# A change to a kernel

A Trainium2 kernel in raw Bass. Each change is traced through the code before it is run; then its result is given, and at the end why.

## The inputs

From the reference program:

~~~python
kernel_name = 'mk_metaformer_d2_conv_nchw1024_r4_6d2b71'
~~~

The reference program's inputs, by name, type and shape:

~~~text
x: float32 [16, 256, 16, 16]
L0_conv_conv_w: float32 [8, 8]
L0_conv_conv_b: float32 [8]
L0_conv_gn_w: float32 [8]
L0_conv_gn_b: float32 [8]
L0_ffn_gate_w: float32 [8, 256]
L0_ffn_w1: float32 [8, 512, 256]
L0_ffn_w2: float32 [8, 256, 512]
L0_ffn_w3: float32 [8, 512, 256]
L1_conv_weight: float32 [256, 256]
L1_conv_bias: float32 [256, 1]
L1_ffn_gate_w: float32 [256, 8]
L1_ffn_gate_b: float32 [8]
L1_ffn_w1: float32 [8, 256, 1024]
L1_ffn_b1: float32 [8, 1024]
L1_ffn_w2: float32 [8, 1024, 256]
L1_ffn_b2: float32 [8, 256]
~~~

## The kernel

This version passes the check below. Parts that the changes do not touch are left out, as marked.

~~~python
from contextlib import ExitStack
import concourse.bass as bass
from concourse import mybir
ALU = mybir.AluOpType
ACT = mybir.ActivationFunctionType
AX = mybir.AxisListType
F32 = mybir.dt.float32
F16 = mybir.dt.float16
I32 = mybir.dt.int32
U32 = mybir.dt.uint32
P = 128
NB, C, HW = 16, 256, 16
L = HW * HW
KC = C // P
HB = NB // 2
UT = L // P
NT = NB * UT
CG = 8
NG = P // CG
E = 8
FH = (512, 1024)
TILE = 256
TILES = (2 * NB * L + E * TILE) // TILE
GROUPS = TILES * TILE // P
XSCALE = 1024.0
BIG = 2.0 ** 14
def bass_metaformer(nc, x, conv_w, conv_b, gn_w, gn_b, gate0, w1, w2, w3, weight, bias,
                    gate1, gate1_b, v1, b1, v2, b2, out):
    ctx = ExitStack()
    with ctx:
        def sb(name, shape, dt=F32):
            return ctx.enter_context(nc.sbuf_tensor(name, shape, dt))
        def sem(name):
            return ctx.enter_context(nc.semaphore(name))
        def sem2(name):
            return [sem(f"{name}_{j}") for j in range(2)]
        rows_x = [nc.dram_tensor(f"rows_x{f}", (NT * P, 2 * C), F16, kind="Internal").ap() for f in range(2)]
        split_v = nc.dram_tensor("split_v", (E, P, 8 * FH[1]), F16, kind="Internal").ap()
        rows_y = [nc.dram_tensor(f"rows_y{f}", ((2 * NT + 2) * P, C), F32, kind="Internal").ap() for f in range(2)]
        bank = [ctx.enter_context(nc.psum_tensor(f"bank{n}", [P, 512], F32)) for n in range(8)]
# ... lines 41 to 45 left out
        region = sb("region", [P, 8192])
        wreg = sb("wreg", [P, 32768])
        line = region[:, 0:2048].rearrange("p (r k b l) -> p r k b l", r=2, k=KC, b=NB)
        sig = region[:, 2048:4096].rearrange("p (r k b l) -> p r k b l", r=2, k=KC, b=NB)
        rows = region[:, :].bitcast(F16).rearrange("p (t c) -> p t c", t=NT)
        gate_act = region[:, 0:2048].rearrange("p (h n) -> p h n", h=4)
        hid_hi = region[:, 2048:3072].bitcast(F16).rearrange("p (c n) -> p c n", n=TILE)
        hid_lo = region[:, 3072:4096].bitcast(F16).rearrange("p (c n) -> p c n", n=TILE)
        hid = region[:, 5120:6144].rearrange("p (h n) -> p h n", h=2)
        b2_all = region[:, 5632:7680].rearrange("p (e c) -> p e c", e=E)
        x_rows = region[:, 4096:4608].bitcast(F16).rearrange("p (g c) -> p g c", g=2)
        y_rows = region[:, 4608:5120].rearrange("p (g c) -> p g c", g=2)
        g = wreg[:, 0:8192].rearrange("p (k n) -> p k n", k=KC)
        gated = wreg[:, 8192:24576].rearrange("p (r k n) -> p r k n", r=2, k=KC)
        x_in = wreg[:, 16384:24576].rearrange("p (b k n) -> p b k n", b=NB, k=KC)
        w1_s = wreg[:, 0:8192].bitcast(F16).rearrange("p (e k s n) -> p e k s n", e=E, k=KC, s=2)
        w3_s = wreg[:, 8192:16384].bitcast(F16).rearrange("p (e k s n) -> p e k s n", e=E, k=KC, s=2)
        w2_s = wreg[:, 16384:24576].bitcast(F16).rearrange("p (e c s n) -> p e c s n", e=E, c=4, s=2)
        stage0 = wreg[:, 24576:30720].rearrange("p (j m n) -> p j m n", j=2, m=3)
        PIECES = 32
        piece_in = wreg[:, 24576:26624].rearrange("p (j m n) -> p j m n", j=2, m=2)
        piece_out = wreg[:, 26624:28672].bitcast(F16).rearrange("p (j m s n) -> p j m s n", j=2, m=2, s=2)
        sum_in = wreg[:, 30720:32256].rearrange("p (j n) -> p j n", j=3)
        v_s = wreg[:, 0:8192].bitcast(F16).rearrange("p (j q m s n) -> p j q m s n", j=2, q=4, m=2, s=2)
        mix = region[:, 5120:6144].rearrange("p (j r k n) -> p j r k n", j=2, r=2, k=KC)
        sig_mix = region[:, 6144:7168].rearrange("p (j k n) -> p j k n", j=2, k=KC)
        own = iter((region[:, a:b] for a, b in [(7168 + 64 * n, 7232 + 64 * n) for n in range(7)]))
        four = lambda v: v.rearrange("p (r k b) -> p r k b", r=2, k=KC)
        coef, a_gn, b_gn, soft, shift = (four(next(own)) for _ in range(5))
        ends = next(own)[:, 0:KC * NB].rearrange("p (k b) -> p k b", k=KC)
        soft_in = next(own)
        soft_t = region[0:64, 7616:7872].rearrange("p (a n) -> p a n", a=2)
        soft_s = region[0:64, 7872:7904].rearrange("p (a n) -> p a n", a=2)
        in_group = region[:, 7904:8032]
        conv_bd = region[:, 8032:8160]
        xn = sb("xn", [P, 2, UT, C])
        xt = sb("xt", [P, 2, KC, L])
        ident = sb("ident", [P, P])
        ident16 = sb("ident16", [P, P], F16)
        ones16 = sb("ones16", [P, 2], F16)
        small8 = region[0:CG, 8176:8176 + CG + 3]
        repeat8 = region[0:CG, 5120:5120 + P]
# ... lines 88 to 92 left out
        st_gn = xt[:, 0].rearrange("p k n -> p (k n)")[:, 0:384].rearrange("p (n s) -> p n s", s=6)
        x_cols = xt[:].rearrange("p j k n -> p (j k n)").bitcast(F16).rearrange(
            "p (j r s k n) -> p j r s k n", j=2, r=2, s=2, k=KC)
        conv1_nat = xn[:, 0].rearrange("p a c -> p (a c)").rearrange("p (q i) -> p q i", q=KC)
        gate0_nat = xt[0:E, 1].rearrange("p k n -> p (k n)")[:, 0:C]
        b1_nat = xt[0:64, 1].rearrange("p k n -> p (k n)")[:, C:C + P]
        gath0 = [[xn[:, 0], xn[:, 1], xt[:, 0], xt[:, 1]],
                 [wreg[:, 14336 + 512 * n:14848 + 512 * n].rearrange("p (a c) -> p a c", a=2) for n in range(4)]]
        gath1 = [wreg[:, 512 * n:512 * n + 512].rearrange("p (a c) -> p a c", a=2) for n in range(4)]
        quart = [v[:, j, h] for v in (xn, xt) for j in range(2) for h in range(2)]
        ex, hot1, hot2, eq, slot_f, incl, tot = (q.rearrange("p (t e) -> p t e", e=E) for q in quart[1:])
        hots16 = quart[0][:, 0:NT * E // 2].bitcast(F16).rearrange("p (t e) -> p t e", e=E)
        xn_all, xt_all = (v.rearrange("p j a c -> p (j a c)") for v in (xn[:], xt[:]))
        hot_lane = xn_all[:, 0:8 * P // 2].bitcast(F16).rearrange("p (b n) -> p b n", n=P)
        by_choice = lambda v: v.rearrange("p (k t) -> p k t", k=2)
        slot_i, lane_i, group_i = (by_choice(xn_all[:, 512 + 64 * q:576 + 64 * q].bitcast(U32)) for q in range(3))
        lane_f, group_f = (by_choice(xn_all[:, 512 + 64 * q:576 + 64 * q]) for q in range(2))
        id_f = by_choice(xt_all[:, 960:1024])
        hot_group = xt_all[:, 0:8 * GROUPS].bitcast(F16).rearrange("p (b v n) -> p b v n", v=2, n=GROUPS)
        hot_one = xt_all[:, 8 * GROUPS:12 * GROUPS].bitcast(F16).rearrange("p (b n) -> p b n", n=GROUPS)
        pad_f, sum_f, to_f = (xn_all[:, 704 + GROUPS * q:704 + GROUPS * (q + 1)] for q in range(3))
        conv1_wt = sb("conv1_wt", [P, KC, C])
# ... lines 115 to 123 left out
        moves = routed[:, 0:2 * GROUPS + 4].bitcast(U32).rearrange("p (g m) -> p g m", m=2)
        before16 = routed[:, 2 * GROUPS + 4:2 * GROUPS + 4 + P // 2].bitcast(F16)
        bias_rows = routed
        fetch_now, put_now = sb("fetch_now", [P, 2], U32), sb("put_now", [P, 2], U32)
        first_rows = sb("first_rows", [P, 2], U32)
        count16 = sb("count16", [P, P], F16)
        lane = sb("lane", [P, 3])
        b1_t = sb("b1_t", [P, E, 8])
        sum_piece = wreg[:, 32256:32256 + 2 * PIECES].rearrange("p (m q) -> p m q", m=2)
        own1 = iter(wreg[:, 32320 + 24 * n:32344 + 24 * n] for n in range(6))
        by_expert = lambda name: [sb(name, [P, E, 3]), next(own1).rearrange("p (e m) -> p e m", m=3)]
        peak, peak_all, pw, inv, scl = (by_expert(name) for name in ("peak", "peak_all", "pw", "inv", "scl"))
# ... lines 136 to 139 left out
        mean_gn, var_gn, rstd_gn = (wide[:, 256 + 64 * q:320 + 64 * q] for q in range(3))
        step = sem("vector_step")
        consts = sem("consts")
        params = sem("params")
        x_loaded = [sem(f"x_loaded_{q}") for q in range(4)]
        x_turned, x_copied = sem2("x_turned"), sem2("x_copied")
        stats = sem("stats")
        var_ready, sd_ready = sem("var_ready"), sem("sd_ready")
        norm_order = {0: 1, 4: 2, 1: 3, 2: 4, 3: 5}
        xn_ready, xn_turned, xt_ready, xt_used = sem2("xn_ready"), sem2("xn_turned"), sem2("xt_ready"), sem2("xt_used")
        bd_ready, lines_ready, gates_psum, sig_ready = sem("bd_ready"), sem("lines_ready"), sem("gates_psum"), sem("sig_ready")
        signed, pool_mid, gated_by_pool = sem("signed"), sem("pool_mid"), sem("gated_by_pool")
        gated_mid, gn_stats = sem("gated_mid"), sem("gn_stats")
        logit_ready, logit_turned, logit_sub, logit_exp = sem("logit_ready"), sem("logit_turned"), sem("logit_sub"), sem("logit_exp")
        soft_ready, soft_turned, shift_ready, shift_psum = sem("soft_ready"), sem("soft_turned"), sem("shift_ready"), sem("shift_psum")
        mix_ready, mix_psum, mix_sig, mix_out = sem2("mix_ready"), sem2("mix_psum"), sem2("mix_sig"), sem2("mix_out")
        mix_turned, mix_added = sem2("mix_turned"), sem2("mix_added")
        fin_turned, fin_copied, fin_stored = sem2("fin_turned"), sem2("fin_copied"), sem2("fin_stored")
        def pairs(eng, body, first=0):
            body(first)
            with eng.Fori(first + 1, HB) as i:
                body(i)
        def image_rows(v):
            return v.rearrange("p (b h w) -> p b h w", b=NB, h=HW)
        def gate_by_rows(eng, r, k):
            gates = sig[:, r, k, :, 0:HW].unsqueeze(3).to_broadcast([P, NB, HW, HW])
            return eng.tensor_tensor(image_rows(gated[:, r, k, :]), image_rows(g[:, k, :]), gates, ALU.mult)
        def gate_by_columns(eng, r, k):
            gates = sig[:, r, k, :, HW:2 * HW].unsqueeze(2).to_broadcast([P, NB, HW, HW])
            o = image_rows(gated[:, r, k, :])
            return eng.tensor_tensor(o, o, gates, ALU.mult)
        def free(eng, semaphore, count):
            if not isinstance(count, int) or count > 0:
                eng.wait_ge(semaphore, count)
        scratch = wreg[:, 32256:32768]
        nat_loaded, nat_turned, nat_copied, bias_loaded = sem("nat_loaded"), sem("nat_turned"), sem("nat_copied"), sem("bias_loaded")
        small_psum, small_ready = sem("small_psum"), sem("small_ready")
        gates_loaded = sem("gates_loaded")
        two = lambda name: [sem(f"{name}{f}") for f in range(2)]
        rows_hi, rows_ready = sem2("rows_hi"), sem2("rows_ready")
        logits_kept, exp_in, exp_out = sem2("logits_kept"), two("exp_in"), two("exp_out")
        hots_ready, counts_psum, moves_ready, rows_stored = two("hots_ready"), two("counts_psum"), two("moves_ready"), two("rows_stored")
        listed, list_taken = sem("listed"), sem("list_taken")
        fetches_copied, puts_copied = two("fetches_copied"), two("puts_copied")
        ids_listed = sem("ids_listed")
        y_used = [sem(f"y_used_{n}") for n in range(4)]
        y_gathered = [[sem(f"y_gathered_{n}") for n in range(4)], x_loaded]
        y_half = two("y_half")
        peak_ready, peak_spread = sem("peak_ready"), two("peak_spread")
        scan0_loaded = sem2("scan0_loaded")
        piece_loaded, piece_hi, piece_lo, piece_stored = sem("piece_loaded"), sem("piece_hi"), sem("piece_lo"), sem("piece_stored")
        sum_loaded, summed, peak1_ready = [sem(f"sum_loaded{j}") for j in range(3)], sem("summed"), sem("peak1_ready")
        v_loaded = sem2("v_loaded")
        stage_loaded = sem2("stage_loaded")
        w_scale, w_turned, w_hi, w_lo = two("w_scale"), sem("w_turned"), sem("w_hi"), sem("w_lo")
        before_again = sem("before_again")
        fac_ready = two("fac_ready")
        xr_loaded, xc_ready = ([two(f"{name}{r}_") for r in range(2)] for name in ("xr_loaded", "xc_ready"))
        z_ready, silu_done, hid_ready, hi_ready, lo_ready = two("z_ready"), two("silu_done"), sem("hid_ready"), two("hi_ready"), two("lo_ready")
        y_ready, y_copied, y_free = two("y_ready"), two("y_copied"), two("y_free")
        bias_added, conv_added = sem2("bias_added"), sem2("conv_added")
        block = ctx.enter_context(nc.Block())
        @block.sync
        def _(sp):
            for q in range(4):
                sp.dma_start(x_in[:, 4 * q:4 * q + 4].rearrange("p b k n -> p (b k) n"),
                             x[4 * q:4 * q + 4].rearrange("b (k p) l -> p (b k) l", p=P)).then_inc(x_loaded[q], 16)
            sp.dma_start(conv1_nat, weight.rearrange("(q p) i -> p q i", p=P)).then_inc(nat_loaded, 16)
            sp.dma_start(gate0_nat, gate0).then_inc(nat_loaded, 16)
            sp.dma_start(b1_nat, b1.rearrange("e (c n) -> (e c) n", n=P)).then_inc(nat_loaded, 16)
            sp.dma_start(small8[:, 0:CG], conv_w.rearrange("o i -> i o"), allow_slow_non_contiguous=True).then_inc(params, 16)
            for c, v in enumerate((conv_b, gn_w, gn_b)):
                sp.dma_start(small8[:, CG + c:CG + c + 1], v.rearrange("(c a) -> c a", a=1)).then_inc(params, 16)
            sp.dma_start(gate_w[:, 1], gate1.rearrange("(k p) e -> p k e", p=P)).then_inc(gates_loaded, 16)
            def load_stage0(e, j, loaded):
                for m, w in enumerate((w1, w3)):
                    sp.dma_start(stage0[:, j, m].rearrange("p (c d) -> p c d", c=4),
                                 w[bass.ds(e, 1)].rearrange("a (c p) d -> p (a c) d", p=P)).then_inc(loaded[j], 16)
                sp.dma_start(stage0[:, j, 2].rearrange("p (c h) -> p c h", c=KC),
                             w2[bass.ds(e, 1)].rearrange("a (c p) h -> p (a c) h", p=P)).then_inc(loaded[j], 16)
            v1_rows, v2_rows = v1.rearrange("e (k p) f -> (e k) p f", p=P), v2.rearrange("e (q c p) d -> (e q) p c d", c=2, p=P)
            def load_half(to, m, n):
                if m == 0:
                    return sp.dma_start(to, v1_rows[bass.ds(n // 2, 1), :, bass.ds(n % 2 * 512, 512)].rearrange("a p f -> p (a f)"))
                return sp.dma_start(to.rearrange("p (c d) -> p c d", c=2), v2_rows[bass.ds(n, 1)].rearrange("a p c d -> p (a c) d"))
            def store_rows(f, i):
                for j in range(2):
                    sp.wait_ge(rows_ready[j], HB * f + i + 1)
                sp.dma_start(rows_x[f][bass.ds(i * 4 * P, 4 * P)].rearrange("(t p) c -> p t c", p=P),
                             rows[:, bass.ds(4 * i, 4), :]).then_inc(rows_stored[f], 16)
            def load_outputs(f, i, side=0):
                by_token = rows_y[f][0:2 * NT * P].rearrange("(k t p) c -> p k t c", k=2, p=P)
                for q in range(4):
                    free(sp, y_used[q], HB * f + i - (1 - f))
                    sp.dma_start((gath0[side], gath1)[f][q],
                                 by_token[:, :, bass.ds(4 * i + q, 1), :].rearrange("p k t c -> p (k t) c")
                                 ).then_inc(y_gathered[side][q], 16)
            for j in range(2):
                load_stage0(j, j, scan0_loaded)
            for n in range(2 * PIECES):
                free(sp, summed, n - 2)
                load_half(sum_in[:, n % 3], n % 2, n // 2).then_inc(sum_loaded[n % 3], 16)
            with sp.Fori(0, HB // 2 - 1) as h:
                for j in range(2):
                    store_rows(0, 2 * h + j)
                    sp.wait_ge(peak_ready, 2 * h + j + 1)
                    load_stage0(2 * h + j + 2, j, scan0_loaded)
            for j in range(2):
                store_rows(0, HB - 2 + j)
                sp.wait_ge(peak_ready, E - 1 + j)
                load_stage0(j, j, stage_loaded)
            with sp.Fori(1, E // 2) as i:
                for j in range(2):
                    sp.wait_ge(w_turned, 6 * (2 * i + j - 1))
                    load_stage0(2 * i + j, j, stage_loaded)
            def turn_rows(f, n):
                for r in range(2):
                    sp.wait_ge(xr_loaded[r][f], 16 * (n + 1))
                    to = x_cols[:, bass.ds(n % 2, 1), r].rearrange("p j s k n -> p (j s k) n")
                    sp.dma_start_transpose(to, x_rows[:, r]).then_inc(xc_ready[r][f], 16)
            def load_piece(n):
                slot, piece = (n, n) if isinstance(n, int) else (n % 2, n % PIECES)
                for m in range(2):
                    load_half(piece_in[:, bass.ds(slot, 1), m].rearrange("p j n -> p (j n)"), m, piece).then_inc(piece_loaded, 16)
            def store_piece(n):
                sp.dma_start(split_v[bass.ds(n % PIECES // 4, 1), :, bass.ds(n % 4 * (2 * FH[1]), 2 * FH[1])].rearrange("a p n -> p (a n)"),
                             piece_out[:, bass.ds(n % 2, 1)].rearrange("p j m s n -> p (j m s n)")).then_inc(piece_stored, 16)
            def load_v(e):
                for q in range(4):
                    sp.dma_start(v_s[:, e % 2, q].rearrange("p m s n -> p (m s n)"),
                                 split_v[e, :, q * 2 * FH[1]:(q + 1) * 2 * FH[1]]).then_inc(v_loaded[e % 2], 16)
            def turn_tiles(f):
                sp.wait_ge(moves_ready[f], 1)
                edges = [sp.value_load(bounds[0:1, e:e + 1], min_val=0, max_val=TILES) for e in range(E + 1)]
                turn_rows(f, 0)
                turn_rows(f, 1)
                if f == 0:
                    sp.wait_ge(w_turned, 6 * E)
                    load_piece(0)
                for e in range(E):
                    with sp.Fori(edges[e], edges[e + 1]) as n:
                        sp.wait_ge(z_ready[f], 4 * n + 4)
                        turn_rows(f, n + 2)
                        if f == 0:
                            with sp.Fori(n, n + 1) as m:
                                sp.wait_ge(piece_loaded, 32 * m + 32)
                            load_piece(n + 1)
                            split = sp.snap(n + 1)
                            sp.wait_ge(piece_lo, split)
                            store_piece(n)
                    if f == 1 and e < E - 2:
                        with sp.Fori(edges[e + 1], edges[e + 1] + 1) as m:
                            sp.wait_ge(y_ready[1], m)
                        load_v(e + 2)
                return edges[E]
            total = turn_tiles(0)
            for waited, each, more in ((piece_loaded, 32, 32), (piece_stored, 16, 0), (xc_ready[0][0], 16, 32),
                                       (xc_ready[1][0], 16, 32), (y_free[0], 32, 16)):
                with sp.Fori(total, total + 1) as m:
                    sp.wait_ge(waited, each * m + more)
            sp.dma_start(bias_rows[:], bias.rearrange("c a -> (c a)").partition_broadcast(P)).then_inc(bias_loaded, 16)
            for i in range(HB):
                load_outputs(0, i, i % 2)
            for e in range(2):
                load_v(e)
            with sp.Fori(0, HB) as i:
                store_rows(1, i)
            total = turn_tiles(1)
            for r in range(2):
                sp.wait_ge(xc_ready[r][1], 16 * total + 32)
            sp.wait_ge(y_free[1], 32 * total + 16)
            pairs(sp, lambda i: load_outputs(1, i))
        CONSTS = 17
        @block.gpsimd
        def _(pool):
            ones, wide_i = scratch[:, 0:P], scratch[:, 2 * P:3 * P].bitcast(I32)
            nc.gpsimd.memset(ones, 1.0).then_inc(consts, 1)
# ... lines 317 to 354 left out
            def fetch(f, r, row_list):
                nc.gpsimd.indirect_dma_start(x_rows[:, r, :], None, rows_x[f],
                                             bass.IndirectOffsetOnAxis(ap=row_list, axis=0)
                                             ).then_inc(xr_loaded[r][f], 16)
            def after(n, waits):
                with pool.Fori(n, n + 1) as m:
                    waits(m)
            def spread_peaks(f):
                nc.gpsimd.partition_all_reduce(peak_all[f][:].rearrange("p e m -> p (e m)"), peak[f][:].rearrange("p e m -> p (e m)"),
                                               P, bass.bass_isa.ReduceOp.max).then_inc(peak_spread[f], 1)
            def feed_experts(f):
# ... lines 366 to 377 left out
                def put(n):
                    pool.wait_ge(y_free[f], 32 * n + 16)
                    nc.gpsimd.tensor_copy(put_now[:], moves[:, bass.ds(2 * n, 2), 1]).then_inc(puts_copied[f], 1)
                    def may_put(m):
                        pool.wait_ge(puts_copied[f], m + 1)
                        pool.wait_ge(y_copied[f], m + 1)
                    after(n, may_put)
                    for g_ in range(2):
                        nc.gpsimd.indirect_dma_start(rows_y[f], bass.IndirectOffsetOnAxis(ap=put_now[:, g_:g_ + 1], axis=0),
                                                     y_rows[:, g_, :], None).then_inc(y_free[f], 16)
                def fetch_next(n):
                    if not isinstance(n, int):
                        for r in range(2):
                            pool.wait_ge(xr_loaded[r][f], 16 * n + 16)
                    nc.gpsimd.tensor_copy(fetch_now[:], moves[:, bass.ds(2 * n, 2), 0]).then_inc(fetches_copied[f], 1)
                    after(n, lambda m: pool.wait_ge(fetches_copied[f], m + 1))
                    for r in range(2):
                        after(n, lambda m: pool.wait_ge(xc_ready[r][f], 16 * m + 16))
                        fetch(f, r, fetch_now[:, r:r + 1])
                fetch_next(0)
                with pool.Fori(0, total) as n:
                    fetch_next(n + 1)
                    put(n)
                def all_done(m):
                    for r in range(2):
                        pool.wait_ge(xr_loaded[r][f], 16 * m + 48)
                    pool.wait_ge(y_free[f], 32 * m + 48)
                after(total - 1, all_done)
            def add_bias(i):
                for j in range(2):
                    pool.wait_ge(xn_ready[j], HB * 2 + i + 1)
                    t = tok[:, bass.ds(4 * i + 2 * j, UT), :]
                    nc.gpsimd.tensor_tensor(t, t, bias_rows[:].unsqueeze(1).to_broadcast([P, UT, C]), ALU.add
                                            ).then_inc(bias_added[j], 1)
            for f in range(2):
                feed_experts(f)
                if f == 0:
                    pool.wait_ge(bias_loaded, 16)
                    with pool.Fori(0, HB) as i:
                        add_bias(i)
                    for j in range(2):
# ... lines 419 to 422 left out
        def _(pe):
            def norm_turn(s, i, j):
                pe.wait_ge(xn_ready[j], HB * s + i + 1)
                free(pe, xt_ready[j], HB * s + i)
                to = turn[j][:].rearrange("p (k n) -> p k n", k=KC)
                for k in range(KC):
                    for h in range(UT):
                        last = pe.transpose(to[:, k, h * P:(h + 1) * P], xn[:, j, h, k * P:(k + 1) * P], ident[:])
                last.then_inc(xn_turned[j], 1)
            def turn_images(i):
                for j in range(2):
                    pe.wait_ge(x_loaded[i // 2], 16)
                    free(pe, x_copied[j], i)
                    to = turn[j][:].rearrange("p (h c) -> p h c", h=UT)
                    for h in range(UT):
                        for k in range(KC):
                            last = pe.transpose(to[:, h, k * P:(k + 1) * P], x_in[:, 2 * i + j, k, h * P:(h + 1) * P], ident[:])
                    last.then_inc(x_turned[j], 1)
# ... lines 441 to 452 left out
            def turn_normed(i):
                for j in range(2):
                    norm_turn(0, i, j)
# ... lines 456 to 469 left out
            def mix_sums(i, j):
                pe.wait_ge(mix_ready[j], i + 1)
                free(pe, mix_sig[j], i)
                for k in range(KC):
                    for r in range(2):
                        u = 2 * i + j
                        last = pe.matmul(zb[j][:, k * L:(k + 1) * L], mix[:, j, r, k], gated[:, r, k, u * L:(u + 1) * L],
                                         start=(r == 0), stop=(r == 1))
                last.then_inc(mix_psum[j], 1)
            def turn_gated(i, j):
                pe.wait_ge(mix_out[j], i + 1)
                free(pe, mix_added[j], i)
                to = turn[j][:].rearrange("p (h c) -> p h c", h=UT)
                for h in range(UT):
                    for k in range(KC):
                        last = pe.transpose(to[:, h, k * P:(k + 1) * P], sig_mix[:, j, k, h * P:(h + 1) * P], ident[:])
                last.then_inc(mix_turned[j], 1)
# ... lines 487 to 493 left out
            def router(f, i, j):
                pe.wait_ge(xt_ready[j], HB * (2 * f + 1) + i + 1)
                free(pe, logits_kept[j], HB * f + i)
                for h in range(UT):
                    for k in range(KC):
                        last = pe.matmul(zb[j][:, h * E:(h + 1) * E], xt[:, j, k, h * P:(h + 1) * P],
                                         gate_w[:, f, k], start=(k == 0), stop=(k == KC - 1))
                last.then_inc(xt_used[j], 1)
            def routing(f):
                def units(i):
                    for j in range(2):
                        norm_turn(2 * f + 1, i, j)
                    for j in range(2):
                        router(f, i, j)
# ... lines 508 to 514 left out
                def lists(i, start=False, stop=False):
                    for b in range(8):
                        pe.wait_ge(ids_listed, 8 * HB * f + 8 * i + b + 1)
                        pe.matmul(yb[:, 0:2 * GROUPS], hot_lane[:, b], hot_group[:, b].rearrange("p v n -> p (v n)"),
                                  start=start and b == 0, stop=stop and b == 7).then_inc(list_taken, 1)
                lists(0, start=True)
                with pe.Fori(1, HB - 1) as i:
                    lists(i)
                lists(HB - 1, stop=True)
# ... lines 524 to 542 left out
            PARTS = ((0, 0), (0, 1), (1, 0))
# ... lines 544 to 576 left out
            def experts(f, edges):
# ... lines 578 to 581 left out
                for e in range(E):
                    if f == 1:
                        pe.wait_ge(v_loaded[e % 2], 64 * (e // 2 + 1))
                    with pe.Fori(edges[e], edges[e + 1]) as n:
                        for r in range(2):
                            pe.wait_ge(xc_ready[r][f], 16 * n + 16)
                        for h in range(halves):
                            up(f, e, h, n % 2)
# ... lines 590 to 599 left out
            def mix_channels(i, j):
                pe.wait_ge(xt_ready[j], HB * 2 + i + 1)
                free(pe, conv_added[j], i)
                for h in range(UT):
                    for k in range(KC):
                        last = pe.matmul(zb[j][:, h * C:(h + 1) * C], xt[:, j, k, h * P:(h + 1) * P], conv1_wt[:, k],
                                         start=(k == 0), stop=(k == KC - 1))
                last.then_inc(xt_used[j], 1)
            def turn_ahead(i):
                for j in range(2):
                    mix_channels(i, j)
                    norm_turn(2, i + 1, j)
            for j in range(2):
                norm_turn(2, 0, j)
            turn_ahead(0)
            with pe.Fori(1, HB - 1) as i:
                turn_ahead(i)
            for j in range(2):
# ... lines 618 to 621 left out
            def turn_result(i):
                for j in range(2):
                    for h in range(UT):
                        pe.wait_ge(y_used[2 * j + h], HB + i + 1)
                    free(pe, fin_copied[j], i)
                    to = turn[j][:].rearrange("p (k n) -> p k n", k=KC)
                    for k in range(KC):
                        for h in range(UT):
                            last = pe.transpose(to[:, k, h * P:(h + 1) * P], xn[:, j, h, k * P:(k + 1) * P], ident[:])
                    last.then_inc(fin_turned[j], 1)
            pairs(pe, turn_result)
        @block.scalar
        def _(act):
            def deviation(s):
                act.wait_ge(var_ready, norm_order[s])
                r, v = (rstd[:], var[:]) if s < 4 else (rstd_gn, var_gn)
                act.activation(r, v, ACT.Sqrt).then_inc(sd_ready, 1)
            def copy_images(i):
                for j in range(2):
                    act.wait_ge(x_turned[j], i + 1)
                    act.activation(tok[:, bass.ds(4 * i + 2 * j, UT), :].rearrange("p h c -> p (h c)"),
                                   turn[j][:], ACT.Copy).then_inc(x_copied[j], 1)
# ... lines 644 to 650 left out
            deviation(0)
            with act.Fori(0, HB) as i:
                for j in range(2):
                    act.wait_ge(xn_turned[j], i + 1)
# ... lines 655 to 657 left out
            def sum_pieces(first, end):
                for n in range(first, end):
                    act.wait_ge(sum_loaded[n % 3], 16 * (n // 3 + 1))
                    act.activation(sum_in[:, n % 3], sum_in[:, n % 3], ACT.Abs, accum_out=sum_piece[:, n % 2, n // 2:n // 2 + 1]
                                   ).then_inc(summed, 1)
# ... lines 663 to 673 left out
            def mix_gates(i):
                for j in range(2):
                    act.wait_ge(mix_psum[j], i + 1)
                    free(act, mix_turned[j], i)
                    for k in range(KC):
                        last = act.activation(sig_mix[:, j, k], zb[j][:, k * L:(k + 1) * L], ACT.Sigmoid,
                                              bias=shift[:, 1, k, bass.ds(2 * i + j, 1)])
                    last.then_inc(mix_sig[j], 1)
            pairs(act, mix_gates)
            def to_columns(s, i, j):
                act.wait_ge(xn_turned[j], HB * s + i + 1)
                free(act, xt_used[j], HB * (s - 1) + i)
                act.activation(xt[:, j].rearrange("p k n -> p (k n)"), turn[j][:], ACT.Copy).then_inc(xt_ready[j], 1)
            def route(f):
                deviation(2 * f + 1)
                def units(i):
                    for j in range(2):
                        act.wait_ge(xn_ready[j], HB * (2 * f + 1) + i + 1)
                        act.activation(rows[:, bass.ds(4 * i + 2 * j, UT), 0:C], xn[:, j], ACT.Copy, scale=XSCALE
                                       ).then_inc(rows_hi[j], 1)
                        to_columns(2 * f + 1, i, j)
                pairs(act, units)
                act.wait_ge(exp_in[f], 1)
                act.activation(ex, logits, ACT.Exp).then_inc(exp_out[f], 1)
                with act.Fori(0, HB) as i:
                    for b in range(8):
                        act.wait_ge(listed, 8 * HB * f + 8 * i + b + 1)
                        if b % 2 == 0:
                            act.activation(hot_group[:, b, 0], hot_one[:, b], ACT.Copy, scale=lane[:, 0:1])
                        act.activation(hot_group[:, b, 1], hot_one[:, b], ACT.Copy,
                                       scale=id_f[:, b % 2, bass.ds(4 * i + b // 2, 1)]).then_inc(ids_listed, 1)
            def split_hi(n):
                with act.Fori(n, n + 1) as m:
                    act.wait_ge(piece_loaded, 32 * m + 32)
                with act.Fori(n, n + 1) as m:
                    act.wait_ge(piece_stored, 16 * m)
                for m in range(2):
                    act.activation(piece_out[:, bass.ds(n % 2, 1), m, 0].rearrange("p j n -> p (j n)"),
                                   piece_in[:, bass.ds(n % 2, 1), m].rearrange("p j n -> p (j n)"), ACT.Copy,
                                   scale=scl[1][:, bass.ds(n % PIECES // 4, 1), m:m + 1].rearrange("p a b -> p (a b)")
                                   ).then_inc(piece_hi, 1)
            def experts(f, edges):
                halves = FH[f] // (2 * P)
                act.wait_ge(fac_ready[f], 1)
                for e in range(E):
                    with act.Fori(edges[e], edges[e + 1]) as n:
                        for h in range(halves):
                            if f == 0:
                                for c in (2 * h, 2 * h + 1):
                                    act.wait_ge(z_ready[0], 2 * halves * n + c + 1)
                                    act.activation(gate_act[:, h, (c % 2) * TILE:(c % 2 + 1) * TILE], zb[c][:, 0:TILE], ACT.Silu,
                                                   scale=fac[f][:, 0, e:e + 1]).then_inc(silu_done[f], 1)
                                for c in (2 * h, 2 * h + 1):
                                    act.wait_ge(hid_ready, 2 * halves * n + c + 1)
                                    act.activation(hid_hi[:, c], hid[:, h, (c % 2) * TILE:(c % 2 + 1) * TILE], ACT.Copy
                                                   ).then_inc(hi_ready[f], 1)
                            else:
                                act.wait_ge(z_ready[1], halves * n + h + 1)
# ... lines 732 to 755 left out
            deviation(2)
            with act.Fori(0, HB) as i:
                for j in range(2):
                    to_columns(2, i, j)
            route(1)
            experts(1, [edge(e) for e in range(E + 1)])
            def store_result(i):
                for j in range(2):
                    act.wait_ge(fin_turned[j], i + 1)
                    free(act, fin_stored[j], 16 * i)
                    act.activation(xt[:, j].rearrange("p k n -> p (k n)"), turn[j][:], ACT.Copy).then_inc(fin_copied[j], 1)
                for j in range(2):
                    act.wait_ge(fin_copied[j], i + 1)
                    act.dma_start(out[bass.ds(2 * i + j, 1)].rearrange("a (k p) l -> p (a k) l", p=P), xt[:, j]
                                  ).then_inc(fin_stored[j], 16)
# ... lines 771 to 774 left out
        def _(dve):
            done = [0]
            def chain(ins):
                done[0] += 1
                ins.then_inc(step, 1)
                dve.wait_ge(step, done[0])
# ... lines 781 to 796 left out
            def tile_stats(s, i, j):
                for h in range(UT):
                    t = 4 * i + 2 * j + h
                    dve.bn_stats(st[:, bass.ds(t, 1), :].rearrange("p a b -> p (a b)"),
                                 tok[:, bass.ds(t, 1), :].rearrange("p a b -> p (a b)")).then_inc(stats, 1)
            def norm(s, i, j):
                if s % 2:
                    free(dve, rows_ready[j], HB * (s // 2) + i)
                free(dve, xn_turned[j], HB * s + i)
                for h in range(UT):
                    t = 4 * i + 2 * j + h
                    last = dve.tensor_scalar(xn[:, j, h], tok[:, bass.ds(t, 1), :].rearrange("p a b -> p (a b)"),
                                             mean[:, bass.ds(t, 1)], rstd[:, bass.ds(t, 1)], ALU.subtract, ALU.mult)
                last.then_inc(xn_ready[j], 1)
            with dve.Fori(0, HB) as i:
                for j in range(2):
                    dve.wait_ge(x_copied[j], i + 1)
# ... lines 814 to 816 left out
            def norm_units(i):
                for j in range(2):
                    norm(0, i, j)
# ... lines 820 to 836 left out
            def channel_stats(r, k):
                for b in range(NB):
                    dve.bn_stats(st_gn[:, (r * KC + k) * NB + b, :], gated[:, r, k, b * L:(b + 1) * L]).then_inc(gn_stats, 1)
            def maxima(k):
                return dve.tensor_reduce(ends[:, k], gated[:, 1, k, :].rearrange("p (b n) -> p b n", b=NB), AX.X, ALU.max)
# ... lines 842 to 891 left out
            def masks(i, j):
                free(dve, mix_psum[j], i)
                for r in range(2):
                    for k in range(KC):
                        last = dve.tensor_scalar(mix[:, j, r, k], in_group[:], coef[:, r, k, bass.ds(2 * i + j, 1)],
                                                 None, ALU.mult)
                last.then_inc(mix_ready[j], 1)
            masks(0, 0)
            masks(0, 1)
            def gate_units(i, more):
                for j in range(2):
                    dve.wait_ge(mix_sig[j], i + 1)
                    dve.tensor_tensor(sig_mix[:, j], sig_mix[:, j], g[:, :, bass.ds((2 * i + j) * L, L)],
                                      ALU.mult).then_inc(mix_out[j], 1)
                    if more:
                        masks(i + 1, j)
                for j in range(2):
# ... lines 909 to 911 left out
                for j in range(2):
                    dve.wait_ge(mix_added[j], i + 1)
                    tile_stats(1, i, j)
            with dve.Fori(0, HB - 1) as i:
                gate_units(i, True)
            gate_units(HB - 1, False)
            dve.wait_ge(stats, NT * 2)
            def scan0_peaks(e, j):
                dve.wait_ge(scan0_loaded[j], 24 * (e - j) + 48)
                dve.tensor_reduce(peak[0][:, bass.ds(e, 1), :].rearrange("p a m -> p (a m)"), stage0[:, j], AX.X, ALU.max,
                                  apply_absolute_value=True).then_inc(peak_ready, 1)
            def route(f):
                s = 2 * f + 1
                deviations(s, C, 1e-5)
                def keep_logits(i):
                    for j in range(2):
                        dve.wait_ge(xt_used[j], HB * (s - 1) + i + 1)
                        dve.tensor_copy(logits[:, bass.ds(4 * i + 2 * j, UT), :],
                                        zb[j][:, 0:UT * E].rearrange("p (t e) -> p t e", e=E)).then_inc(logits_kept[j], 1)
                def units(i, i_odd, before=None):
                    for j in range(2):
                        norm(s, i, j)
                    if f == 0:
                        scan0_peaks(i, i_odd)
                    if before is not None:
                        keep_logits(before)
                    for j in range(2):
                        dve.wait_ge(rows_hi[j], HB * f + i + 1)
                        at = rows[:, bass.ds(4 * i + 2 * j, UT), :]
                        dve.scalar_tensor_tensor(at[:, :, C:2 * C], xn[:, j], XSCALE, at[:, :, 0:C], ALU.mult, ALU.subtract
                                                 ).then_inc(rows_ready[j], 1)
                units(0, 0)
                units(1, 1, before=0)
                with dve.Fori(1, HB // 2) as h:
                    for j in range(2):
                        units(2 * h + j, j, before=2 * h + j - 1)
# ... lines 948 to 1012 left out
                def lists(i):
                    for b in range(8):
                        q, k = divmod(b, 2)
                        at = lambda v: v[:, k, bass.ds(4 * i + q, 1)]
                        if f or not isinstance(i, int):
                            dve.wait_ge(list_taken, 8 * HB * f + 8 * i + b - 7)
                        dve.tensor_scalar(hot_lane[:, b], count16[:], at(lane_f), None, ALU.is_equal)
                        if b % 2:
                            dve.tensor_scalar(hot_group[:, b, 0], count16[:, 0:GROUPS], at(group_f), lane[:, 0:1],
                                              ALU.is_equal, ALU.mult)
                        dve.tensor_scalar(hot_one[:, b], count16[:, 0:GROUPS], at(group_f), None, ALU.is_equal).then_inc(listed, 1)
# ... lines 1024 to 1034 left out
                chain(dve.tensor_scalar(moves[:, 0:GROUPS - 2, 0], moves[:, 2:GROUPS, 1], NT * P - 1, None, ALU.bitwise_and))
                chain(dve.memset(moves[:, GROUPS - 2:GROUPS + 2, 0], 0))
                dve.tensor_scalar(first_rows[:], moves[:, 0:2, 1], NT * P - 1, None, ALU.bitwise_and).then_inc(moves_ready[f], 1)
            def scales(f):
                at = lambda v: v[f][:].rearrange("p e m -> p (e m)")
                dve.wait_ge(peak_spread[f], 1)
                chain(dve.tensor_scalar(at(pw).bitcast(U32), at(peak_all).bitcast(U32), 0x7F800000, None, ALU.bitwise_and))
                chain(dve.tensor_scalar(at(pw), at(pw), 2.0 ** -40, None, ALU.max))
                chain(dve.reciprocal(at(inv), at(pw)))
                dve.tensor_scalar(at(scl), at(inv), BIG, None, ALU.mult).then_inc(w_scale[f], 1)
                dve.wait_ge(w_scale[f], 1)
            def peaks1():
                dve.wait_ge(summed, 2 * PIECES)
                dve.tensor_reduce(peak[1][:, :, 2], b1_t[:], AX.X, ALU.max, apply_absolute_value=True)
                dve.tensor_reduce(peak[1][:, :, 0:2].rearrange("p e m -> p m e"),
                                  sum_piece.rearrange("p m (e q) -> p m e q", e=E), AX.X, ALU.max).then_inc(peak1_ready, 1)
            def split_lo(n):
                with dve.Fori(n, n + 1) as m:
                    dve.wait_ge(piece_hi, 2 * m + 2)
                for m in range(2):
                    hi, lo = (piece_out[:, bass.ds(n % 2, 1), m, s_].rearrange("p j n -> p (j n)") for s_ in range(2))
                    last = dve.scalar_tensor_tensor(lo, piece_in[:, bass.ds(n % 2, 1), m].rearrange("p j n -> p (j n)"),
                                                    scl[1][:, bass.ds(n % PIECES // 4, 1), m:m + 1].rearrange("p a b -> p (a b)"),
                                                    hi, ALU.mult, ALU.subtract)
                last.then_inc(piece_lo, 1)
            def lows0(e):
                for q in range(6):
                    m, k = divmod(q, 2)
                    dve.wait_ge(w_hi, 6 * e + q + 1)
                    if m < 2:
                        to, hi = ((w1_s, w3_s)[m][:, e, k, s_, :] for s_ in (1, 0))
                        src = zb[q][:]
                    else:
                        to, hi = (w2_s[:, e, 2 * k:2 * k + 2, s_, :] for s_ in (1, 0))
                        src = turn[k][:].rearrange("p (c n) -> p c n", c=2)
                    dve.scalar_tensor_tensor(to, src, scl[0][:, e, m:m + 1], hi, ALU.mult, ALU.subtract).then_inc(w_lo, 1)
            def factors(f):
                p = [pw[f][:, :, m] for m in range(3)]
                if f == 0:
                    chain(dve.tensor_scalar(fac[f][:, 0], p[0], 2.0 ** -24, None, ALU.mult))
                    chain(dve.tensor_scalar(fac[f][:, 1], inv[f][:, :, 0], 2.0 ** -27, None, ALU.mult))
# ... lines 1076 to 1085 left out
            def experts(f, edges):
                halves = FH[f] // (2 * P)
                for e in range(E):
                    with dve.Fori(edges[e], edges[e + 1]) as n:
                        for h in range(halves):
                            if f == 1:
# ... lines 1092 to 1145 left out
            def combine_tiles(i, side):
                for j in range(2):
                    combine(0, i, j, None, side)
                for q in range(4):
                    dve.wait_ge(y_used[q], i + 1)
                    t = 4 * i + q
                    dve.bn_stats(st[:, bass.ds(t, 1), :].rearrange("p a b -> p (a b)"),
                                 tok[:, bass.ds(t, 1), :].rearrange("p a b -> p (a b)")).then_inc(stats, 1)
            with dve.Fori(0, E // 2) as h:
                for side in range(2):
                    combine_tiles(2 * h + side, side)
            dve.wait_ge(stats, NT * 3)
            deviations(2, C, 1e-6)
            def add_mixed(i):
                for j in range(2):
                    dve.wait_ge(xt_used[j], HB + i + 1)
                    dve.wait_ge(bias_added[j], i + 1)
                    t = tok[:, bass.ds(4 * i + 2 * j, UT), :].rearrange("p h c -> p (h c)")
                    dve.tensor_tensor(t, t, zb[j][:], ALU.add).then_inc(conv_added[j], 1)
                for j in range(2):
                    dve.wait_ge(conv_added[j], i + 1)
                    tile_stats(3, i, j)
            for j in range(2):
                norm(2, 0, j)
            with dve.Fori(0, HB - 1) as i:
                for j in range(2):
                    norm(2, i + 1, j)
# ... lines 1173 to 1177 left out
            def final_units(i):
                for j in range(2):
                    free(dve, fin_turned[j], i)
                    combine(1, i, j, xn[:, j])
            pairs(dve, final_units)
_INS = ["x", "L0_conv_conv_w", "L0_conv_conv_b", "L0_conv_gn_w", "L0_conv_gn_b", "L0_ffn_gate_w", "L0_ffn_w1",
        "L0_ffn_w2", "L0_ffn_w3", "L1_conv_weight", "L1_conv_bias", "L1_ffn_gate_w", "L1_ffn_gate_b", "L1_ffn_w1",
        "L1_ffn_b1", "L1_ffn_w2", "L1_ffn_b2"]
def kernel(**inputs):
# ... lines 1187 to 1193 left out
    for name in _INS:
# ... lines 1195 to 1198 left out
        args.append(nc.dram_tensor(f"in_{name}_dram", a.shape, _mybir.dt.from_np(a.dtype), kind="ExternalInput").ap())
    args.append(nc.dram_tensor("out_dram", (NB, C, L), _mybir.dt.float32, kind="ExternalOutput").ap())
# ... lines 1201 to 1204 left out
~~~

## The check

Each version is built for the chip and then run in the instruction-level simulator with its race detector on. The run must end, and the outputs must be finite and agree with the reference within bounds. A version can fail by a data race, a semaphore race, a deadlock, NaN or inf, wrong values, a read of memory that it has not written, or a refusal by the build. The simulator fills memory that was never written with NaN and refuses most reads of bytes that still belong to an earlier tile. The race detector takes semaphore waits and drains, with what follows from them, as order. Queue order serves between TensorE's matmuls and transposes, except in the row-tile case below; on another engine it does not order a compute instruction's write after an earlier compute instruction's read, whatever the distance. It also counts as data races, when nothing orders them, two engines on one PSUM bank and 32-partition quadrant, reads included; two matmuls from different row tiles of one tiling mode into one bank and quadrant; and two Pool instructions in which different Q7 cores both read or both write the same 16 partitions, the cores being counted from each operand's start partition. A wait on an engine's compute instruction covers its earlier compute instructions. Most reads of SBUF or PSUM bytes last written under another tensor's name are refused, padding included.

## Change 1, to the kernel above

~~~diff
--- before.py
+++ after.py
@@ -64,7 +64,7 @@
         stage0 = wreg[:, 24576:30720].rearrange("p (j m n) -> p j m n", j=2, m=3)
         PIECES = 32
         piece_in = wreg[:, 24576:26624].rearrange("p (j m n) -> p j m n", j=2, m=2)
-        piece_out = wreg[:, 26624:28672].bitcast(F16).rearrange("p (j m s n) -> p j m s n", j=2, m=2, s=2)
+        piece_out = wreg[:, 26624:29696].bitcast(F16).rearrange("p (j m s n) -> p j m s n", j=3, m=2, s=2)
         sum_in = wreg[:, 30720:32256].rearrange("p (j n) -> p j n", j=3)
         v_s = wreg[:, 0:8192].bitcast(F16).rearrange("p (j q m s n) -> p j q m s n", j=2, q=4, m=2, s=2)
         mix = region[:, 5120:6144].rearrange("p (j r k n) -> p j r k n", j=2, r=2, k=KC)
@@ -189,7 +189,7 @@
         scan0_loaded = sem2("scan0_loaded")
         piece_loaded, piece_hi, piece_lo, piece_stored = sem("piece_loaded"), sem("piece_hi"), sem("piece_lo"), sem("piece_stored")
         sum_loaded, summed, peak1_ready = [sem(f"sum_loaded{j}") for j in range(3)], sem("summed"), sem("peak1_ready")
-        v_loaded = sem2("v_loaded")
+        v_loaded, sp_passed = sem2("v_loaded"), sem("sp_passed")
         stage_loaded = sem2("stage_loaded")
         w_scale, w_turned, w_hi, w_lo = two("w_scale"), sem("w_turned"), sem("w_hi"), sem("w_lo")
         before_again = sem("before_again")
@@ -263,7 +263,7 @@
                     load_half(piece_in[:, bass.ds(slot, 1), m].rearrange("p j n -> p (j n)"), m, piece).then_inc(piece_loaded, 16)
             def store_piece(n):
                 sp.dma_start(split_v[bass.ds(n % PIECES // 4, 1), :, bass.ds(n % 4 * (2 * FH[1]), 2 * FH[1])].rearrange("a p n -> p (a n)"),
-                             piece_out[:, bass.ds(n % 2, 1)].rearrange("p j m s n -> p (j m s n)")).then_inc(piece_stored, 16)
+                             piece_out[:, bass.ds(n % 3, 1)].rearrange("p j m s n -> p (j m s n)")).then_inc(piece_stored, 16)
             def load_v(e):
                 for q in range(4):
                     sp.dma_start(v_s[:, e % 2, q].rearrange("p m s n -> p (m s n)"),
@@ -276,24 +276,26 @@
                 if f == 0:
                     sp.wait_ge(w_turned, 6 * E)
                     load_piece(0)
+                    sp.wait_ge(piece_loaded, 32)
+                    load_piece(1)
                 for e in range(E):
                     with sp.Fori(edges[e], edges[e + 1]) as n:
                         sp.wait_ge(z_ready[f], 4 * n + 4)
                         turn_rows(f, n + 2)
                         if f == 0:
-                            with sp.Fori(n, n + 1) as m:
-                                sp.wait_ge(piece_loaded, 32 * m + 32)
-                            load_piece(n + 1)
-                            split = sp.snap(n + 1)
-                            sp.wait_ge(piece_lo, split)
+                            for waited, each, more in ((piece_stored, 16, 0), (piece_loaded, 32, 64), (piece_lo, 1, 1)):
+                                with sp.Fori(n, n + 1) as m:
+                                    sp.wait_ge(waited, each * m + more)
+                                    sp.sem_inc(sp_passed, 1)
                             store_piece(n)
+                            load_piece(n + 2)
                     if f == 1 and e < E - 2:
                         with sp.Fori(edges[e + 1], edges[e + 1] + 1) as m:
                             sp.wait_ge(y_ready[1], m)
                         load_v(e + 2)
                 return edges[E]
             total = turn_tiles(0)
-            for waited, each, more in ((piece_loaded, 32, 32), (piece_stored, 16, 0), (xc_ready[0][0], 16, 32),
+            for waited, each, more in ((piece_loaded, 32, 64), (piece_stored, 16, 0), (xc_ready[0][0], 16, 32),
                                        (xc_ready[1][0], 16, 32), (y_free[0], 32, 16)):
                 with sp.Fori(total, total + 1) as m:
                     sp.wait_ge(waited, each * m + more)
@@ -705,10 +707,8 @@
             def split_hi(n):
                 with act.Fori(n, n + 1) as m:
                     act.wait_ge(piece_loaded, 32 * m + 32)
-                with act.Fori(n, n + 1) as m:
-                    act.wait_ge(piece_stored, 16 * m)
                 for m in range(2):
-                    act.activation(piece_out[:, bass.ds(n % 2, 1), m, 0].rearrange("p j n -> p (j n)"),
+                    act.activation(piece_out[:, bass.ds(n % 3, 1), m, 0].rearrange("p j n -> p (j n)"),
                                    piece_in[:, bass.ds(n % 2, 1), m].rearrange("p j n -> p (j n)"), ACT.Copy,
                                    scale=scl[1][:, bass.ds(n % PIECES // 4, 1), m:m + 1].rearrange("p a b -> p (a b)")
                                    ).then_inc(piece_hi, 1)
@@ -1052,7 +1052,7 @@
                 with dve.Fori(n, n + 1) as m:
                     dve.wait_ge(piece_hi, 2 * m + 2)
                 for m in range(2):
-                    hi, lo = (piece_out[:, bass.ds(n % 2, 1), m, s_].rearrange("p j n -> p (j n)") for s_ in range(2))
+                    hi, lo = (piece_out[:, bass.ds(n % 3, 1), m, s_].rearrange("p j n -> p (j n)") for s_ in range(2))
                     last = dve.scalar_tensor_tensor(lo, piece_in[:, bass.ds(n % 2, 1), m].rearrange("p j n -> p (j n)"),
                                                     scl[1][:, bass.ds(n % PIECES // 4, 1), m:m + 1].rearrange("p a b -> p (a b)"),
                                                     hi, ALU.mult, ALU.subtract)
~~~

### Trace

1. Hunks in order.
   - `piece_out`: two slots become three, `wreg[:, 26624:29696]`.
   - A new semaphore, `sp_passed`.
   - `store_piece` reads slot `n % 3`.
   - `turn_tiles(0)`: adds a wait for 32 and `load_piece(1)` up front. Per trip it waits on `piece_stored` 16n, `piece_loaded` 32n+64 and `piece_lo` n+1, each wait followed by `sem_inc(sp_passed, 1)`, then runs `store_piece(n)` and `load_piece(n + 2)`.
   - Tail wait on `piece_loaded`: 32·total+64.
   - `split_hi`: the `piece_stored` wait goes, and it writes slot `n % 3`.
   - `split_lo`: reads and writes slot `n % 3`.

2. Shape of `piece_out`. One slot is m=2 × s=2 × 512 F16 = 2048 halves = 1024 words. Three slots are 3072 words, and 26624+3072 = 29696, so the rearrange is exact. `wreg` itself does not grow. Slot 0 is 26624:27648, slot 1 is 27648:28672 and slot 2 is 28672:29696. `piece_in` ends at 26624 and `sum_in` begins at 30720, so neither is touched.

3. Does slot 2 meet another owner of 28672:29696? `stage0` covers 24576:30720, and its j=1 half is 27648:30720. Its last readers are the PE turns, counted by `w_turned`. SP runs `sp.wait_ge(w_turned, 6 * E)` before `load_piece(0)`, and ACT writes slot 2 only after `piece_loaded` reaches 96. That chain orders the last `stage0` reads before the write. The earlier peak scans on DVE are followed by `peak_ready` waits on SP before the same area is reloaded. Both belong to `wreg`, so the tensor name is unchanged. `v_s`, `gath0` side 1 and `gath1` all end at or below 16384. `own1` and `scratch` start at 32256 or above. No printed view overlaps slot 2 during or after the split phase.

4. Can ACT overwrite a slot whose store is still running? This is the wait that was removed. `split_hi(n)` writes slot n%3, last read by `store_piece(n-3)`. ACT still waits `piece_loaded` >= 32n+32.
   - n=0 and n=1: loads 0 and 1 come from the prologue, and the slots are unused by stores.
   - n=2: load 2 is issued in trip 0, and slot 2 has no earlier store.
   - n=3: slot 0, read by store 0. Load 3 is issued in trip 1, after `piece_stored` >= 16. Only store 0 has been issued at that wait, so 16 means it has landed in full.
   - n=20: load 20 is issued in trip 18, after `piece_stored` >= 288. Stores 0..17 are 18·16 = 288, so store 17, the one on slot 2, is complete.
   - n=39, if total is 40: trip 37 waited for 592 = 37·16, which covers store 36.

   ACT's load wait therefore carries the store order transitively.

5. Could the `piece_loaded` count be met by the wrong DMAs? The Trainium skill's DMA page warns that two DMAs in flight on one semaphore can fill a count for each other. Here load 1 starts only after `sp.wait_ge(piece_loaded, 32)`. Trip n waits for 32n+64, which is every load issued so far (0..n+1), before `load_piece(n + 2)`. Only the two halves of one piece are in flight at a time, and every wait names their full sum. ACT's 32n+32 cannot include any increment from load n+1, because that load is issued after 32n+32 was reached. The same holds for `piece_stored`: trip n waits for 16n before store n is issued. Each threshold is met by one set of increments.

6. Is `piece_in` overwritten early? `load_piece(n + 2)` writes slot n%2, read by `split_hi(n)` and `split_lo(n)`. SP has waited `piece_lo` >= n+1. That increment is on the last DVE instruction of `split_lo(n)`, and a wait on it covers the earlier one. DVE had waited `piece_hi` >= 2n+2, which covers both ACT reads. For load 2 in trip 0, `piece_lo` >= 1 closes slot 0. `load_piece(1)` goes to slot 1 through the integer branch `(n, n)`. Its sources are `v1_rows[0]` columns 512:1024 and `v2_rows[1]`, both in range.

7. Is `piece_out` safe between ACT, DVE and the store? `hi` in slot n%3 was last read on DVE by `split_lo(n-3)`. ACT's load wait implies trip n-2 passed `piece_lo` >= n-1, so that read is over. DVE's write of `lo` follows `piece_hi`, which follows ACT's wait, so store n-3 is finished for it too. `store_piece(n)` follows `piece_lo` >= n+1, which also carries ACT's high half. All three users index `n % 3`, so store n sends the bytes of piece n.

8. Can the new order deadlock? Trip n waits for stores 0..n-1 and loads 0..n+1, all already issued by SP itself. `piece_lo` n+1 needs the splits of tile n, which need load n, issued two trips earlier or in the prologue. The calls of `split_hi` and `split_lo` sit in left-out lines of `experts`. Compared with the former order, load n+1 now comes from trip n-1, before trip n begins. ACT also lost a wait. The added `piece_stored` wait depends on DMA progress only. No cycle appears. At n=0 the wait on `piece_stored` has threshold 0 and passes.

9. Counts at the end. `TILES` = (8192+2048)/256 = 40. Loads issued: 2 + total, or 32·total+64, which the tail waits for. Stores: total, or 16·total. Wrapped pieces use `% PIECES` for source and destination. Store 32 rewrites piece 0 of `split_v` after `piece_stored` >= 512, so store 0 has landed, and the values are the same. Total is at least 32, since 8192 routed rows need 32 tiles, so every piece is stored. `load_v` follows the tail waits.

10. Builder questions. `sp_passed` is incremented only by SP and waited on by nobody, reaching at most 120, so no wait can race with it. The printed semaphores number about 150 against the 256 on the core, of which some are reserved, so one more likely fits. `sp.sem_inc` is a sequencer-only semaphore operation. It is not used here as a completion signal, so the PSUM page's warning about trailing sequencer increments costs nothing. The runtime `n % 3` is new, because printed runtime remainders use powers of two. The Trainium skill does not say whether a register remainder by 3 is accepted. Its range 0..2 fits j=3. The removed `snap(n + 1)` frees a register, and the one-trip loops hold theirs briefly. A build refusal is a residual risk with no line showing it.

11. Weighing. The riskiest new access is ACT's write of `piece_out` slot n%3 without its own `piece_stored` wait. It is closed by SP's `(piece_stored, 16, 0)` wait in trip n-2, before the `load_piece` that ACT waits for. Load counts, slot reuse, tail totals and space all agree. What remains is acceptance of `n % 3` and `sem_inc` by the build. The forecast is a pass.

Verdict before the run: it passes the check (chance of passing: 83 in 100).

### Result

The version passed the check. It also gave the right result on a Trainium2 chip.

## Why change 1 passed

A near version failed with a semaphore race:

~~~text
SemaphoreRace: Activation (I-12030) waits for semaphore $204 piece_loaded >= 32, which can be met by SP (I-398) (incremented it to 16), SP (I-399) (incremented it to 32) and also by SP (I-400) (incremented it to 48), SP (I-401) (incremented it to 64): on hardware the wait may pass after either.
~~~

From that version to this one:

~~~diff
--- before.py
+++ after.py
@@ -190,5 +190,5 @@
         piece_loaded, piece_hi, piece_lo, piece_stored = sem("piece_loaded"), sem("piece_hi"), sem("piece_lo"), sem("piece_stored")
         sum_loaded, summed, peak1_ready = [sem(f"sum_loaded{j}") for j in range(3)], sem("summed"), sem("peak1_ready")
-        v_loaded = sem2("v_loaded")
+        v_loaded, sp_passed = sem2("v_loaded"), sem("sp_passed")
         stage_loaded = sem2("stage_loaded")
         w_scale, w_turned, w_hi, w_lo = two("w_scale"), sem("w_turned"), sem("w_hi"), sem("w_lo")
@@ -277,4 +277,5 @@
                     sp.wait_ge(w_turned, 6 * E)
                     load_piece(0)
+                    sp.wait_ge(piece_loaded, 32)
                     load_piece(1)
                 for e in range(E):
@@ -283,11 +284,9 @@
                         turn_rows(f, n + 2)
                         if f == 0:
-                            with sp.Fori(n, n + 1) as m:
-                                sp.wait_ge(piece_stored, 16 * m)
-                            split = sp.snap(n + 1)
-                            sp.wait_ge(piece_lo, split)
+                            for waited, each, more in ((piece_stored, 16, 0), (piece_loaded, 32, 64), (piece_lo, 1, 1)):
+                                with sp.Fori(n, n + 1) as m:
+                                    sp.wait_ge(waited, each * m + more)
+                                    sp.sem_inc(sp_passed, 1)
                             store_piece(n)
-                            with sp.Fori(n, n + 1) as m:
-                                sp.wait_ge(piece_loaded, 32 * m + 64)
                             load_piece(n + 2)
                     if f == 1 and e < E - 2:
~~~

The easiest place to break is the prologue of `turn_tiles(0)`, where two pieces are loaded before the first trip. Each `load_piece` issues two DMAs, and each adds 16 to the one semaphore `piece_loaded`. In `split_hi(0)` ACT waits `piece_loaded` for `32 * m + 32`, which is 32, meaning both halves of piece 0.

`sp.wait_ge(piece_loaded, 32)` now stands between `load_piece(0)` and `load_piece(1)`, so only the halves of piece 0 can make up that 32.

The near version lacked this line. Its message says that the Activation wait for `piece_loaded >= 32` can be met by SP I-398 and I-399, and also by I-400 and I-401. They bring the count to 16, 32, 48 and 64, so they are the first four increments of `piece_loaded`: the two halves of piece 0 and of piece 1, four DMAs issued with no wait between the pairs. One half of each piece could give 32 while the other half of piece 0 is still landing. ACT would then split stale words; that effect on values is not run.

The deciding rule is in the message, "on hardware the wait may pass after either", and in the Trainium skill's DMA page: two DMAs in flight on one semaphore can fill a count for each other, and DMAs on one queue need not complete in order.

The trace in hindsight. The forecast was right. Step 5 decided it: it asked whether the wrong DMAs could meet the `piece_loaded` count, and closed that with the new prologue wait, the very line the near version lacks. Step 11 named the dropped `piece_stored` wait as the riskiest place instead. That is a real risk, and step 4 closes it: 288 = 18·16 and 592 = 37·16 recount correctly. Step 8 rested partly on the left-out callers in `experts`, and step 10 on an open question about the builder. The pass settles both doubts of step 10 for this build: `n % 3` on a loop register and `sem_inc` are accepted. The result also shows no deadlock.

To carry over. When a prefetch is deepened so that a second load is issued before the loop, and both loads count on one semaphore, check that the first load's full count is reached before the second is issued. A consumer's exact threshold is otherwise open to increments from either load.
